# A change to a kernel

A Trainium2 kernel in raw Bass. Each change is traced through the code before it is run; then its result is given, and at the end why.

## The inputs

From the reference program:

~~~python
kernel_name = 'mk_decoder_postln_d1_seqx_r2_cdb7c6'
~~~

The reference program's inputs, by name, type and shape:

~~~text
x: float32 [4, 1024, 512]
ctx_1024: float32 [4, 1024, 512]
L0_attn_wq: float32 [512, 512]
L0_attn_bq: float32 [512]
L0_attn_wk: float32 [512, 512]
L0_attn_bk: float32 [512]
L0_attn_wv: float32 [512, 512]
L0_attn_bv: float32 [512]
L0_attn_wo: float32 [512, 512]
L0_attn_bo: float32 [512]
L0_attn_pw1: float32 [3, 256, 512]
L0_attn_pb1: float32 [3, 256]
L0_attn_pw2: float32 [3, 16, 256]
L0_attn_pb2: float32 [3, 16]
L0_attn_sw1: float32 [256, 512]
L0_attn_sb1: float32 [256]
L0_attn_sw2: float32 [3, 256]
L0_attn_sb2: float32 [3]
L0_xattn_W_Q: float32 [16, 512, 32]
L0_xattn_W_K: float32 [16, 512, 32]
L0_xattn_W_V: float32 [16, 512, 32]
L0_xattn_g_w: float32 [512, 512]
L0_xattn_g_b: float32 [512]
L0_xattn_out_w: float32 [512, 512]
L0_xattn_out_b: float32 [512]
L0_ffn_clip_x: float32 [1]
L0_ffn_clip_down: float32 [1]
L0_ffn_w_gate: float32 [1408, 512]
L0_ffn_w_up: float32 [1408, 512]
L0_ffn_w_down: float32 [512, 1408]
~~~

## The kernel

This version passes the check below. Parts that the changes do not touch are left out, as marked.

~~~python
from contextlib import ExitStack
import numpy as np
import concourse.bass as bass
from concourse import mybir
F32 = mybir.dt.float32
F16 = mybir.dt.float16
BF16 = mybir.dt.bfloat16
ALU = mybir.AluOpType
ACT = mybir.ActivationFunctionType
AXX = mybir.AxisListType.X
P = 128
B, L, D, H, HD = 4, 1024, 512, 16, 32
NT = L // P
I = 1408
IT = I // P
XS = 16.0
WS = 1024.0
US = 1.0 / (XS * WS)
QS = 256.0
EPS = 1e-5
MAGIC = 12582912.0
QMAX = 127.0
SWAP = [i ^ 1 for i in range(32)]
class Queue:
    def __init__(self, sem):
        self.sem, self.n, self.items, self.seen = sem, 0, [], {}
    def wait(self, *tokens):
        need = {}
        for t in tokens:
            if t is not None:
                need[id(t[0])] = max(need.get(id(t[0]), (0, None))[0], t[1]), t[0]
        for k, (v, s) in need.items():
            if self.seen.get(k, 0) < v:
                self.seen[k] = v
                self.items.append(("wait", s, v))
    def run(self, fn, *tokens, inc=True):
        self.wait(*tokens)
        self.items.append(("do", fn, inc))
        if inc:
            self.n += 1
        return (self.sem, self.n)
    def dma(self, dsem, fn, *tokens):
        self.wait(*tokens)
        dsem.n += 16
        self.items.append(("dma", fn, dsem.sem))
        return (dsem.sem, dsem.n)
    def emit(self, eng):
        for it in self.items:
            if it[0] == "wait":
                eng.wait_ge(it[1], it[2])
            elif it[0] == "do":
                ins = it[1](eng)
                if it[2]:
                    ins.then_inc(self.sem, 1)
            else:
                it[1](eng).then_inc(it[2], 16)
class DSem:
    def __init__(self, sem):
        self.sem, self.n = sem, 0
    @property
    def last(self):
        return (self.sem, self.n)
class Ring:
    def __init__(self, bufs):
        self.bufs, self.i, self.free = bufs, -1, [[] for _ in bufs]
    def next(self):
        self.i = (self.i + 1) % len(self.bufs)
        return self.i, self.bufs[self.i], self.free[self.i]
    def release(self, i, *tokens):
        self.free[i] = list(tokens)
class Phase:
    def __init__(self, nc, name):
        self.nc, self.name = nc, name
        self.ctx = ExitStack()
        self.pe, self.act, self.dve, self.pool, self.sp = (
            Queue(self.sem(n)) for n in ("pe", "act", "dve", "pool", "sp"))
        self.ndma = 0
    def sem(self, n):
        return self.ctx.enter_context(self.nc.semaphore(f"{self.name}_{n}"))
    def dsem(self):
        self.ndma += 1
        return DSem(self.sem(f"d{self.ndma}"))
    def sb(self, n, shape, dt):
        return self.ctx.enter_context(self.nc.sbuf_tensor(f"{self.name}_{n}", shape, dt))
    def banks(self, n, k, dt=F32):
        return [self.ctx.enter_context(
            self.nc.psum_tensor(f"{self.name}_{n}{i}", [P, 512 if dt == F32 else 1024], dt)) for i in range(k)]
    def close(self, *last):
        self.sp.wait(*last)
        with self.nc.Block() as block:
            block.sync(self.sp.emit)
            block.scalar(self.act.emit)
            block.vector(self.dve.emit)
            block.gpsimd(self.pool.emit)
            block.tensor(self.pe.emit)
        self.ctx.close()
def spread(main, extra):
    done = 0
    for i, step in enumerate(main):
        step()
        upto = (i + 1) * len(extra) // len(main)
        while done < upto:
            extra[done]()
            done += 1
    for step in extra[done:]:
        step()
def split_weight(ph, src, hi, lo, ready, scale):
    th = ph.act.run(lambda e: e.activation(hi, src, ACT.Copy, scale=scale), *ready)
    tl = ph.dve.run(lambda e: e.scalar_tensor_tensor(lo, src, scale, hi, ALU.mult, ALU.subtract), th)
    return th, tl
def norm_stats(ph, y, st, ag, col, ready):
    t = ph.dve.run(lambda e: e.bn_stats(st[:, col, :], y), *ready)
    return ph.dve.run(lambda e: e.bn_aggr(ag[:, col, :], st[:, col, :]), t)
def norm_scale(ph, ag, sd, rs, n, ready):
    t = ph.act.run(lambda e: e.activation(sd[:, 0:n], ag[:, 0:n, 1], ACT.Sqrt, bias=ph.eps[:, 0:1]), *ready)
    return ph.dve.run(lambda e: e.reciprocal(rs[:, 0:n], sd[:, 0:n]), t)
def load(ph, dst, src, *tokens):
    d = ph.dsem()
    return ph.sp.dma(d, lambda e: e.dma_start(dst, src), *tokens)
def set_eps(ph):
    ph.eps = ph.sb("eps", [P, 1], F32)
    ph.eps_t = ph.pool.run(lambda e: e.memset(ph.eps[:, :], EPS))
def attention_phase(nc, A, x1d):
    ph = Phase(nc, "a")
    pe, act, dve, pool, sp = ph.pe, ph.act, ph.dve, ph.pool, ph.sp
    sb = ph.sb
    set_eps(ph)
# ... lines 128 to 137 left out
    jmask = sb("jmask", [P, 16], F32)
    identb = sb("identb", [P, P], BF16)
    identf = sb("identf", [P, P], F32)
    mqk, mkq = sb("mqk", [P, P], BF16), sb("mkq", [P, P], BF16)
    ones = sb("ones", [P, P], F32)
    Qs = [sb(f"Qs{i}", [P, 4, L], F16) for i in range(2)]
    Ks = [sb(f"Ks{i}", [P, 4, L], F16) for i in range(2)]
    tmp = Ring([sb(f"tmp{i}", [P, 512], F32) for i in range(2)])
    parts = {n: (sb(f"{n}ph", [P, L], F16), sb(f"{n}pl", [P, L], F16)) for n in "qk"}
    V = [sb(f"V{i}", [P, NT, D], F32) for i in range(2)]
    Pr = Ring([sb(f"P{i}", [P, 512], F32) for i in range(6)])
    Oh, Ol = sb("Oh", [P, 4, L], F16), sb("Ol", [P, 4, L], F16)
    rsum, onrm = sb("rsum", [P, 512], F32), sb("onrm", [P, 512], F32)
    nm = sb("nm", [P, 64], F32)
    nm2 = sb("nm2", [P, 32], F32)
    nmT = sb("nmT", [32, P], F16)
    xt = Ring([sb(f"xt{i}", [P, D], F32) for i in range(4)])
    st, ag = sb("st", [P, 4, 6], F32), sb("ag", [P, 4, 2], F32)
    sd, rs = sb("sd", [P, 4], F32), sb("rs", [P, 4], F32)
    xm = sb("xm", [P, 4], F32)
    hpre, hid = sb("hpre", [P, 8], F32), sb("hid", [P, 8], F32)
    lg = sb("lg", [1, 64], F32)
    le = sb("le", [1, 64], F32)
    lm = sb("lm", [1, 8], F32)
    hg = sb("hg", [1, 16], F32)
    gsel, gsc = sb("gsel", [P, 16], F32), sb("gsc", [P, 4], F32)
    qsc, qbi = [sb(f"qsc{i}", [P, 4], F32) for i in range(2)], [sb(f"qbi{i}", [P, 4], F32) for i in range(2)]
    MX, ST, PJ = Ring(ph.banks("mx", 2)), Ring(ph.banks("st", 2)), Ring(ph.banks("pj", 2))
    OB, SB = ph.banks("o", 2)
    xd = A["xT"]
    d_x = ph.dsem()
    def load_x(b, *tokens):
        return sp.dma(d_x, lambda e: e.dma_start(stage[:, :, :], xd[b].rearrange("(k p) t -> p k t", p=P)), *tokens)
    t_x = {0: load_x(0)}
    wst = V[1]
    t_w = {}
    for n, s in (("wq", 0), ("wk", 1)):
        ld = load(ph, wst[:, 4 * s:4 * s + 4, :], A[n].rearrange("(k p) o -> p k o", p=P))
        t_w[n] = split_weight(ph, wst[:, 4 * s:4 * s + 4, :], Wh[n][:, :, :], Wl[n][:, :, :], [ld], WS)
    small = []
    for dst, src in ((sw1[:, :, :], A["sw1T"].rearrange("(k p) c -> p k c", p=P)),
                     (pw1[:, :, :], A["pw1T"].rearrange("(k p) c -> p k c", p=P)),
                     (sw2[:, :, :], A["sw2T"].rearrange("(k p) c -> p k c", p=P)),
                     (pw2[:, :, :], A["pw2T"].rearrange("(k p) c -> p k c", p=P)),
                     (b1[:, :], A["b1"]), (b2[:, :], A["b2"]), (bqk[:, :], A["bqk"]),
                     (bv[:, :], A["bv"].partition_broadcast(P)), (bo[:, :], A["bo"].partition_broadcast(P)),
                     (jmask[:, :], A["c_jmask"]), (identf[:, :], A["c_ident"]), (ones[:, :], A["c_ones"])):
        small.append(load(ph, dst, src))
    cm = xt.bufs
    tc = []
    for i, (dst, src) in enumerate(((identb, A["c_ident"]), (mqk, A["c_mqk"]), (mkq, A["c_mkq"]))):
        ld = load(ph, cm[i][:, 0:P], src)
        tc.append(dve.run(lambda e, d=dst, i=i: e.tensor_copy(d[:, :], cm[i][:, 0:P]), ld))
    for i in range(3):
        xt.release(i, tc[i])
    for i in range(2):
        tk = dve.run(lambda e, i=i: e.memset(Ks[i][96:97, :, :], 1.0))
    tc.append(tk)
    for n, s in (("wv", 0), ("wo", 1)):
        ld = load(ph, wst[:, 4 * s:4 * s + 4, :], A[n].rearrange("(k p) o -> p k o", p=P), *t_w[("wq", "wk")[s]])
        t_w[n] = split_weight(ph, wst[:, 4 * s:4 * s + 4, :], Wh[n][:, :, :], Wl[n][:, :, :], [ld], WS)
    t_wst = [t_w["wv"], t_w["wo"]]
    state = {"xfree": [], "split": {}, "V": {}, "Vfree": [[], [t for p in t_wst for t in p]],
             "gate": {}, "stack": {}, "sfree": [[], []], "qkfree": {"q": [], "k": []}, "neg": {},
             "Ofree": {0: [], 1: []}, "O": {}, "obfree": [], "nfree": [], "outs": [], "xmT": {}}
    def split_x(b):
        def go():
            red = dve.run(lambda e: e.tensor_reduce(xm[:, :], stage[:, :, :], AXX, ALU.add), t_x[b],
                          *state["xmT"].get(b - 1, []))
            toks = []
            for k in range(4):
                th = act.run(lambda e, k=k: e.activation(xh[:, k, :], stage[:, k, :], ACT.Copy, scale=XS),
                             t_x[b], *state["xfree"])
                tl = dve.run(lambda e, k=k: e.scalar_tensor_tensor(
                    xl[:, k, :], stage[:, k, :], XS, xh[:, k, :], ALU.mult, ALU.subtract), th)
                toks += [th, tl]
            state["split"][b] = toks
            state["xm"] = red
            if b + 1 < B:
                t_x[b + 1] = load_x(b + 1, *toks, red)
        return go
    def policy(b):
        def go():
            i, pb, free = PJ.next()
            for c in range(8):
                w, c0 = (sw1, c * 128) if c < 2 else (pw1, (c - 2) * 128)
                for k in range(4):
                    t = pe.run(lambda e, w=w, c0=c0, c=c, k=k: e.matmul(
                        pb[:, c:c + 1], w[:, k, c0:c0 + 128], xm[:, k:k + 1], start=(k == 0), stop=(k == 3)),
                        state["xm"], *free, *small, inc=(c == 7 and k == 3))
            state["xmT"][b] = [t]
            t = dve.run(lambda e: e.scalar_tensor_tensor(
                hpre[:, :], pb[:, 0:8], 1.0 / L, b1[:, :], ALU.mult, ALU.add), t)
            t = act.run(lambda e: e.activation(hid[:, :], hpre[:, :], ACT.Gelu), t)
            for h2 in range(2):
                pe.run(lambda e, h2=h2: e.matmul(pb[0:1, 64:67], hid[:, h2:h2 + 1], sw2[:, h2, :],
                                                 start=(h2 == 0), stop=(h2 == 1)), t, inc=False)
            for p in range(3):
                for h2 in range(2):
                    tm = pe.run(lambda e, p=p, h2=h2: e.matmul(
                        pb[0:1, 67 + 16 * p:83 + 16 * p], hid[:, 2 + 2 * p + h2:3 + 2 * p + h2],
                        pw2[:, 2 * p + h2, :], start=(h2 == 0), stop=(h2 == 1)), t, inc=(p == 2 and h2 == 1))
            t = dve.run(lambda e: e.tensor_tensor(lg[:, 0:51], pb[0:1, 64:115], b2[:, :], ALU.add), tm)
            t = dve.run(lambda e: e.tensor_reduce(lm[:, 0:1], lg[:, 0:3], AXX, ALU.max), t)
            t = dve.run(lambda e: e.tensor_reduce(
                lm[:, 1:4], lg[:, 3:51].rearrange("a (p h) -> a p h", p=3), AXX, ALU.max), t)
            t = dve.run(lambda e: e.tensor_scalar(le[:, 0:3], lg[:, 0:3], lm[:, 0:1], None, ALU.subtract), t)
            for p in range(3):
                t = dve.run(lambda e, p=p: e.tensor_scalar(
                    le[:, 3 + 16 * p:19 + 16 * p], lg[:, 3 + 16 * p:19 + 16 * p], lm[:, 1 + p:2 + p], None,
                    ALU.subtract), t)
            t = act.run(lambda e: e.activation(lg[:, 0:51], le[:, 0:51], ACT.Exp), t)
            t = dve.run(lambda e: e.tensor_reduce(lm[:, 4:5], lg[:, 0:3], AXX, ALU.add), t)
            t = dve.run(lambda e: e.tensor_reduce(
                lm[:, 5:8], lg[:, 3:51].rearrange("a (p h) -> a p h", p=3), AXX, ALU.add), t)
            t = dve.run(lambda e: e.reciprocal(lm[:, 0:4], lm[:, 4:8]), t)
            t = dve.run(lambda e: e.tensor_tensor(le[:, 0:3], lg[:, 0:3], lm[:, 1:4], ALU.mult), t)
            t = dve.run(lambda e: e.tensor_scalar(le[:, 0:3], le[:, 0:3], lm[:, 0:1], None, ALU.mult), t)
            t = dve.run(lambda e: e.tensor_scalar(hg[:, :], lg[:, 3:19], le[:, 0:1], None, ALU.mult), t)
            for p in (1, 2):
                t = dve.run(lambda e, p=p: e.scalar_tensor_tensor(
                    hg[:, :], lg[:, 3 + 16 * p:19 + 16 * p], le[:, p:p + 1], hg[:, :], ALU.mult, ALU.add), t)
            t = pe.run(lambda e: e.matmul(pb[:, 128:144], ones[0:1, :], hg[:, :], start=True, stop=True), t)
            t = dve.run(lambda e: e.tensor_tensor(gsel[:, :], pb[:, 128:144], jmask[:, :], ALU.mult), t)
            PJ.release(i, t)
            t = dve.run(lambda e: e.tensor_reduce(
                gsc[:, :], gsel[:, :].rearrange("p (g j) -> p g j", g=4), AXX, ALU.add), t)
            c = HD ** -0.5
            s = b % 2
            t = dve.run(lambda e: e.tensor_scalar(qsc[s][:, :], gsc[:, :], US * c, None, ALU.mult), t)
            t = dve.run(lambda e: e.scalar_tensor_tensor(
                qbi[s][:, :], gsc[:, :], c, bqk[:, 0:4], ALU.mult, ALU.mult), t)
            state["gate"][b] = t
        return go
    def mm3(out, a, ah, al, bh, bl, ready, sl):
        n = 0
        for k in range(4):
            for u, v in ((ah, bh), (al, bh), (ah, bl)):
                t = pe.run(lambda e, u=u, v=v, k=k, n=n: e.matmul(
                    out, *sl(u, v, k), start=(n == 0), stop=(n == 11)), *ready, inc=(n == 11))
                n += 1
        return t
    def vproj(b, t):
        def go():
            i, pb, free = PJ.next()
            tm = mm3(pb[:, :], None, xh, xl, Wh["wv"], Wl["wv"],
                     [*free, *state["split"][b], *t_w["wv"]],
                     lambda u, v, k: (u[:, k, t * P:(t + 1) * P], v[:, k, :]))
            v = V[b % 2]
            tv = dve.run(lambda e: e.scalar_tensor_tensor(v[:, t, :], pb[:, :], US, bv[:, :], ALU.mult, ALU.add),
                         tm, *small, *state["Vfree"][b % 2])
            PJ.release(i, tv)
            state["V"].setdefault(b, []).append(tv)
            state["lastproj"] = tm
        return go
    stacks = []
    d_stack = [[ph.dsem() for _ in range(2)] for _ in range(2)]
    def qkproj(b, g, n, hf):
        u = b * 4 + g
        s = u % 2
        w = "w" + n
        hi, lo = parts[n]
        def go():
            i, pb, free = PJ.next()
            tm = mm3(pb[:, :], None, Wh[w], Wl[w], xh, xl, [*free, *state["split"][b], *t_w[w]],
                     lambda p, q, k: (p[:, k, g * P:(g + 1) * P], q[:, k, hf * 512:(hf + 1) * 512]))
            state["lastproj"] = tm
            ti, tb, tfree = tmp.next()
            if n == "q":
                sc, bi, dep = qsc[b % 2][:, g:g + 1], qbi[b % 2][:, g:g + 1], [state["gate"][b]]
            else:
                sc, bi, dep = US, bqk[:, 4 + g:5 + g], small
            t = act.run(lambda e: e.activation(tb[:, :], pb[:, :], ACT.Identity, bias=bi, scale=sc), tm, *dep, *tfree)
            PJ.release(i, t)
            cs = slice(hf * 512, (hf + 1) * 512)
            th = pool.run(lambda e: e.tensor_copy(hi[:, cs], tb[:, :]), t, *state["qkfree"][n])
            tl = dve.run(lambda e: e.tensor_tensor(lo[:, cs], tb[:, :], hi[:, cs], ALU.subtract), th,
                         *state["qkfree"][n])
            tmp.release(ti, tl)
            if hf == 1:
                dst = (Qs if n == "q" else Ks)[s]
                ds = d_stack[s][n == "k"]
                rows = (hi, lo, hi) if n == "q" else (hi, hi, lo)
                def stack():
                    for r, src in enumerate(rows):
                        for j in range(4):
                            td = sp.dma(ds, lambda e, r=r, j=j, src=src: e.dma_start(
                                dst[32 * r:32 * r + 32, j, :], src[32 * j:32 * j + 32, :]), th, tl,
                                *state["sfree"][s])
                    state["qkfree"][n] = [td]
                    state["stack"].setdefault(u, []).append(td)
                stacks.append(stack)
        return go
    def maxpass(b, g):
        u = b * 4 + g
        s = u % 2
        steps = []
        marks = []
        def piece(j, qt, hf):
            def go():
                i, pb, free = MX.next()
                n = min(512, (qt + 1) * P - hf * 512)
                diag = qt // 4 == hf
                t = pe.run(lambda e: e.matmul(pb[:, 0:n], Qs[s][0:96, j, qt * P:(qt + 1) * P],
                                              Ks[s][0:96, j, hf * 512:hf * 512 + n], start=True, stop=not diag),
                           *free, *state["stack"][u], inc=not diag)
                if diag:
                    t = pe.run(lambda e: e.matmul(pb[:, n - P:n], identb[:, :], mqk[:, :], start=False, stop=True),
                               *tc)
                col = (j * 8 + qt) * 2 + hf
                t = dve.run(lambda e: e.tensor_reduce(nm[:, col:col + 1], pb[:, 0:n], AXX, ALU.max), t,
                            *state["nfree"])
                MX.release(i, t)
                if hf == 0 and qt < 4:
                    t = dve.run(lambda e: e.tensor_copy(nm[:, col + 1:col + 2], nm[:, col:col + 1]), t)
                marks.append(t)
            return go
        def finish():
            t = dve.run(lambda e: e.tensor_reduce(
                nm2[:, :], nm[:, :].rearrange("p (a c) -> p a c", c=2), AXX, ALU.max), marks[-1], *state["nfree"])
            i, pb, free = PJ.next()
            tm = pe.run(lambda e: e.transpose(pb[0:32, 0:P], nm2[:, :], identf[:, :]), t, *free, *small)
            ta = act.run(lambda e: e.activation(nmT[:, :], pb[0:32, 0:P], ACT.Copy, scale=-1.0), tm,
                         *([state["neg"][u - 1]] if u else []))
            PJ.release(i, ta)
            state["nfree"] = [tm]
            state["neg"][u] = sp.dma(d_neg, lambda e: e.dma_start(Qs[s][96:97, :, :], nmT[:, :]), ta)
        for j in range(4):
            for qt in range(8):
                for hf in range(1 + qt // 4):
                    steps.append(piece(j, qt, hf))
        steps.append(finish)
        return steps
    d_neg = ph.dsem()
    def core(b, g, qb):
        u = b * 4 + g
        s = u % 2
        v = V[b % 2]
        todo = [(j, kt) for j in range(4) for kt in range(4 * (qb + 1))]
        held = []
        last = []
        def first(j, kt):
            i, pb, free = ST.next()
            off = max(0, kt * P - qb * 512)
            diag = kt >= 4 * qb
            t = pe.run(lambda e: e.matmul(pb[:, off:512], Ks[s][0:97, j, kt * P:(kt + 1) * P],
                                          Qs[s][0:97, j, qb * 512 + off:(qb + 1) * 512], start=True, stop=not diag),
                       *free, *state["stack"][u], state["neg"][u], inc=not diag)
            if diag:
                t = pe.run(lambda e: e.matmul(pb[:, off:off + P], identb[:, :], mkq[:, :], start=False, stop=True))
            pi, p, pfree = Pr.next()
            ta = act.run(lambda e: e.activation(p[:, off:512], pb[:, off:512], ACT.Exp), t, *pfree)
            ST.release(i, ta)
            held.append((j, kt, off, pi, p, ta))
        def second():
            j, kt, off, pi, p, ta = held.pop(0)
            end = kt == 4 * qb + 3
            h = g * 4 + j
            pe.run(lambda e: e.matmul(OB[32 * j:32 * j + 32, off:512], v[:, kt, h * HD:(h + 1) * HD], p[:, off:512],
                                      start=(kt == 0), stop=end), ta, *state["V"][b], *state["obfree"], inc=False)
            t = pe.run(lambda e: e.matmul(SB[32 * j:32 * j + 32, off:512], ones[:, 0:32], p[:, off:512],
                                          start=(kt == 0), stop=end))
            Pr.release(pi, t)
            last[:] = [t]
        def step(n):
            def go():
                first(*todo[n])
                if len(held) > 2:
                    second()
                if n == len(todo) - 1:
                    while held:
                        second()
                    finish()
            return go
        def finish():
            cs = slice(qb * 512, (qb + 1) * 512)
            t = dve.run(lambda e: e.reciprocal(rsum[:, :], SB[:, :]), *last)
            t = dve.run(lambda e: e.scalar_tensor_tensor(onrm[:, :], OB[:, :], XS, rsum[:, :], ALU.mult, ALU.mult), t,
                        *state.get("onfree", []))
            state["obfree"] = [t]
            th = pool.run(lambda e: e.tensor_copy(Oh[:, g, cs], onrm[:, :]), t, *state["Ofree"][qb])
            tl = pool.run(lambda e: e.tensor_tensor(Ol[:, g, cs], onrm[:, :], Oh[:, g, cs], ALU.subtract), th)
            state["onfree"] = [tl]
            state["O"].setdefault((b, qb), []).append(tl)
            if qb == 1:
                state["sfree"][s] = last[:]
                if g == 3:
                    state["Vfree"][b % 2] = last[:]
        return [step(n) for n in range(len(todo))]
    xres = A["x"]
    d_xt = [ph.dsem() for _ in range(4)]
    d_out = [ph.dsem() for _ in range(4)]
    def wo_half(b, qb):
        tiles = []
        def tile(k):
            def go():
                t = qb * 4 + k
                r0 = b * L + t * P
                yi, y, yfree = xt.next()
                tl = sp.dma(d_xt[yi], lambda e: e.dma_start(y[:, :], xres[r0:r0 + P, :]), *yfree)
                ty = pool.run(lambda e: e.tensor_tensor(y[:, :], y[:, :], bo[:, :], ALU.add), tl, *small)
                i, pb, free = PJ.next()
                tm = mm3(pb[:, :], None, Oh, Ol, Wh["wo"], Wl["wo"], [*free, *state["O"][(b, qb)], *t_w["wo"]],
                         lambda p, q, kk: (p[:, kk, t * P:(t + 1) * P], q[:, kk, :]))
                state["Ofree"][qb] = [tm]
                ty = dve.run(lambda e: e.scalar_tensor_tensor(y[:, :], pb[:, :], US, y[:, :], ALU.mult, ALU.add),
                             tm, ty)
                PJ.release(i, ty)
                ts = norm_stats(ph, y[:, :], st, ag, k, [ty])
                tiles.append((yi, y, r0, ts))
                if k == 3:
                    tr = norm_scale(ph, ag, sd, rs, 4, [ts, ph.eps_t])
                    for kk, (yi2, y2, r2, _) in enumerate(tiles):
                        tn = dve.run(lambda e, kk=kk, y2=y2: e.tensor_scalar(
                            y2[:, :], y2[:, :], ag[:, kk, 0:1], rs[:, kk:kk + 1], ALU.subtract, ALU.mult), tr)
                        to = sp.dma(d_out[yi2], lambda e, y2=y2, r2=r2: e.dma_start(x1d[r2:r2 + P, :], y2[:, :]), tn)
                        xt.release(yi2, to)
            return go
        return [tile(k) for k in range(4)]
    units = [(b, g) for b in range(B) for g in range(4)]
    def stage_a(n):
        if n >= len(units):
            return []
        b, g = units[n]
        steps = []
        if g == 0:
            steps += [split_x(b), policy(b)] + [vproj(b, t) for t in range(NT)]
        steps += [qkproj(b, g, n2, hf) for n2 in "kq" for hf in range(2)]
        if g == 3:
            steps.append(lambda: state.__setitem__("xfree", [state["lastproj"]]))
        return steps
    def flush():
        while stacks:
            stacks.pop(0)()
    def stage_b(n):
        return maxpass(*units[n]) if n < len(units) else []
    for f in stage_a(0) + [flush] + stage_a(1) + [flush] + stage_b(0):
        f()
    for n, (b, g) in enumerate(units):
        pre = wo_half(b - 1, 0) + wo_half(b - 1, 1) if g == 0 and b > 0 else []
        bg = stage_b(n + 1) + stage_a(n + 2)
        k = len(bg) // 3
        spread(core(b, g, 0), pre + bg[:k])
        spread(core(b, g, 1), bg[k:])
        flush()
    for f in wo_half(B - 1, 0) + wo_half(B - 1, 1):
        f()
    ph.close(*[d.last for d in d_out])
def retention_phase(nc, A, x1d, x2d, amax):
    ph = Phase(nc, "r")
    pe, act, dve, pool, sp = ph.pe, ph.act, ph.dve, ph.pool, ph.sp
    sb = ph.sb
    set_eps(ph)
    names = ("WK", "WV", "WQ", "gw", "ow")
    Wh = {n: sb(f"{n}h", [P, 4, D], F16) for n in names}
    Wl = {n: sb(f"{n}l", [P, 4, D], F16) for n in names}
    cosQ, sinQ = sb("cosQ", [P, L], F32), sb("sinQ", [P, L], F32)
    cosK, sinK = sb("cosK", [P, NT, 32], F32), sb("sinK", [P, NT, 16], F32)
    Dm = sb("Dm", [P, H, P], F32)
    qd, kd, gC, blk = (sb(n, [P, 512], F32) for n in ("qd", "kd", "gC", "blk"))
    bones, identf = sb("bones", [P, P], F32), sb("identf", [P, P], F32)
    gb, ob = sb("gb", [P, 4], F32), sb("ob", [P, D], F32)
    wsum = sb("wsum", [P, 64], F32)
    cst = Ring([sb(f"cst{i}", [P, 4, P], F32) for i in range(2)])
    cth = Ring([(sb(f"cth{i}", [P, 4, P], F16), sb(f"ctl{i}", [P, 4, P], F16)) for i in range(2)])
    m1 = Ring([sb(f"m1{i}", [P, D], F32) for i in range(2)])
    m2 = Ring([sb(f"m2{i}", [P, D], F32) for i in range(2)])
    kdr = Ring([sb(f"kdr{i}", [P, D], F32) for i in range(2)])
    kTh, kTl = sb("kTh", [P, 4, L], F16), sb("kTl", [P, 4, L], F16)
    V = sb("V", [P, NT, D], F32)
    S = sb("S", [P, NT, D], F32)
    kvm = sb("kvm", [P, D], F32)
    xrow = Ring([sb(f"xrow{i}", [P, D], F32) for i in range(2)])
    xTh, xTl = sb("xTh", [P, 4, 512], F16), sb("xTl", [P, 4, 512], F16)
    shf = sb("shf", [P, 512], F32)
    qdec = Ring([sb(f"qdec{i}", [P, 512], F32) for i in range(2)])
    qh, ql = sb("qh", [P, 512], F16), sb("ql", [P, 512], F16)
    Qb = Ring([(sb(f"Qbh{i}", [P, 4, 512], F16), sb(f"Qbl{i}", [P, 4, 512], F16)) for i in range(2)])
    AD = Ring([sb(f"AD{i}", [P, 512], F32) for i in range(2)])
    sq, sdv, gate = sb("sq", [P, 512], F32), sb("sdv", [P, 512], F32), sb("gate", [P, 512], F32)
    zh, zl = sb("zh", [P, 4, 512], F16), sb("zl", [P, 4, 512], F16)
    yt = Ring([sb(f"yt{i}", [P, D], F32) for i in range(4)])
    st, ag = sb("st", [P, 4, 6], F32), sb("ag", [P, 4, 2], F32)
    sd, rs = sb("sd", [P, 4], F32), sb("rs", [P, 4], F32)
    PJ = Ring(ph.banks("pj", 3))
    TR = Ring(ph.banks("tr", 1))
    AB = Ring(ph.banks("ab", 2))
    RT = Ring(ph.banks("rt", 1))
    VB = Ring(ph.banks("vb", 1))
    wst = Ring([V[:, 0:4, :], V[:, 4:8, :]])
    t_w = {}
    for n in names:
        i, w, free = wst.next()
        t = load(ph, w, A[n].rearrange("(k p) o -> p k o", p=P), *free)
        if n == "WV":
            wv = w.rearrange("p k (h e) -> p (k h) e", e=HD)
            t = dve.run(lambda e: e.tensor_reduce(wsum[:, :], wv, AXX, ALU.add), t)
            t = dve.run(lambda e: e.scalar_tensor_tensor(
                wv, wsum[:, :].unsqueeze(2).broadcast_to([P, 64, HD]), -1.0 / HD, wv, ALU.mult, ALU.add), t)
        t_w[n] = split_weight(ph, w, Wh[n][:, :, :], Wl[n][:, :, :], [t], WS)
        wst.release(i, *t_w[n])
    t_v = [t for f in wst.free for t in f]
    c = [load(ph, dst, src) for dst, src in (
        (cosQ[:, :], A["c_cosQ"]), (sinQ[:, :], A["c_sinQ"]),
        (cosK[:, :, :], A["c_cosK"].rearrange("(t p) d -> p t d", p=P)),
        (sinK[:, :, :], A["c_sinK"].rearrange("(t p) d -> p t d", p=P)),
        (Dm[:, :, :], A["c_D"]), (qd[:, :], A["c_qd"]), (kd[:, :], A["c_kd"]), (gC[:, :], A["c_gC"]),
        (blk[:, :], A["c_blk"]), (bones[:, :], A["c_bones"]), (identf[:, :], A["c_ident"]),
        (gb[:, :], A["gb"]), (ob[:, :], A["ob"].partition_broadcast(P)))]
    z = [pool.run(lambda e, q=q: e.memset(q[:, :, :], 0.0)) for pair in Qb.bufs for q in pair]
    for i in range(2):
        Qb.release(i, *z)
    state = {"V": {}, "kT": {}, "S": {}, "vfree": t_v, "kTfree": [], "Sfree": [], "xTfree": [], "zfree": [],
             "qhfree": [], "sfree": [], "gfree": [], "outs": [], "kvfree": []}
    d_ct = [ph.dsem() for _ in range(2)]
    def mm3(out, ah, al, bh, bl, ready, sl):
        n = 0
        for k in range(4):
            for u, v in ((ah, bh), (al, bh), (ah, bl)):
                t = pe.run(lambda e, u=u, v=v, k=k, n=n: e.matmul(
                    out, *sl(u, v, k), start=(n == 0), stop=(n == 11)), *ready, inc=(n == 11))
                n += 1
        return t
    def kv_tile(b, t):
        def go():
            ci, cs, cfree = cst.next()
            tl = sp.dma(d_ct[ci], lambda e: e.dma_start(
                cs[:, :, :], A["ctxT"][b, :, t * P:(t + 1) * P].rearrange("(k p) t -> p k t", p=P)), *cfree)
            hi_, (ch, cl), hfree = cth.next()
            th = act.run(lambda e: e.activation(ch[:, :, :], cs[:, :, :], ACT.Copy, scale=XS), tl, *hfree)
            tlo = dve.run(lambda e: e.scalar_tensor_tensor(cl[:, :, :], cs[:, :, :], XS, ch[:, :, :],
                                                           ALU.mult, ALU.subtract), th)
            cst.release(ci, tlo)
# ... lines 571 to 631 left out
    d_out = [ph.dsem() for _ in range(4)]
    def xT_tile(b, hf, k):
        def go():
            r0 = b * L + hf * 512 + k * P
            xi, xr, xfree = xrow.next()
            tl = sp.dma(d_xr[xi], lambda e: e.dma_start(xr[:, :], x1d[r0:r0 + P, :]), *xfree)
            ri, tr, rfree = TR.next()
            for f in range(4):
                tt = pe.run(lambda e, f=f: e.transpose(tr[:, f * P:(f + 1) * P], xr[:, f * P:(f + 1) * P],
                                                       identf[:, :]), tl, *rfree, *c, inc=(f == 3))
            xrow.release(xi, tt)
            tr3 = tr[:, :].rearrange("p (g s) -> p g s", g=4)
            ks = slice(k * P, (k + 1) * P)
            th = act.run(lambda e: e.activation(xTh[:, :, ks], tr3, ACT.Copy, scale=XS), tt, *state["xTfree"])
            tl = dve.run(lambda e: e.scalar_tensor_tensor(xTl[:, :, ks], tr3, XS, xTh[:, :, ks],
                                                          ALU.mult, ALU.subtract), th, *state["xTfree"])
            TR.release(ri, tl)
            state["xT"] = tl
        return go
    def group(b, hf, g):
        gs = slice(g * P, (g + 1) * P)
        ts = slice(hf * 512, (hf + 1) * 512)
        box = {}
# ... lines 655 to 682 left out
        def gating():
            i, pb, free = PJ.next()
            tm = mm3(pb[:, :], Wh["gw"], Wl["gw"], xTh, xTl, [*free, state["xT"], *t_w["gw"]],
                     lambda u, v, k: (u[:, k, gs], v[:, k, :]))
            state["xTlast"] = tm
            t = act.run(lambda e: e.activation(gate[:, :], pb[:, :], ACT.Silu, bias=gb[:, g:g + 1], scale=US), tm,
                        *c, *state["gfree"])
            PJ.release(i, t)
            box["gate"] = t
# ... lines 692 to 723 left out
        def finish():
            Qb.release(box["qi"], box[3][3])
            qdec.release(box["di"], box["ret"])
            rb = box["rb"]
            t = act.run(lambda e: e.activation(sq[:, :], rb[:, :], ACT.Square), box["ret"], *state.get("sqfree", []))
            vi, vb, vfree = VB.next()
            tm = pe.run(lambda e: e.matmul(vb[:, :], bones[:, :], sq[:, :], start=True, stop=True), t, *vfree, *c)
            state["sqfree"] = [tm]
            t = act.run(lambda e: e.activation(sdv[:, :], vb[:, :], ACT.Sqrt, bias=ph.eps[:, 0:1]), tm, ph.eps_t,
                        *state["gfree"])
            VB.release(vi, t)
            t = dve.run(lambda e: e.reciprocal(sdv[:, :], sdv[:, :]), t)
            t = dve.run(lambda e: e.scalar_tensor_tensor(sdv[:, :], rb[:, :], XS, sdv[:, :], ALU.mult, ALU.mult), t)
            RT.release(box["ri"], t)
            t = pool.run(lambda e: e.tensor_tensor(sdv[:, :], sdv[:, :], gate[:, :], ALU.mult), t, box["gate"])
            th = pool.run(lambda e: e.tensor_copy(zh[:, g, :], sdv[:, :]), t, *state["zfree"])
            tz = pool.run(lambda e: e.tensor_tensor(zl[:, g, :], sdv[:, :], zh[:, g, :], ALU.subtract), th)
            state["gfree"] = [tz]
            state["z"] = tz
        return ([query, gating, lambda: scores(0), lambda: scores(1)]
                + [f for cc in range(4) for f in ((lambda cc=cc: retain(cc)),)
                   + (((lambda cc=cc: scores(cc + 2)),) if cc < 2 else ())] + [finish])
    def out_half(b, hf):
        tiles = []
        def tile(k):
            def go():
                r0 = b * L + hf * 512 + k * P
                yi, y, yfree = yt.next()
                tl = sp.dma(d_yt[yi], lambda e: e.dma_start(y[:, :], x1d[r0:r0 + P, :]), *yfree)
                ty = pool.run(lambda e: e.tensor_tensor(y[:, :], y[:, :], ob[:, :], ALU.add), tl, *c)
                i, pb, free = PJ.next()
                tm = mm3(pb[:, :], zh, zl, Wh["ow"], Wl["ow"], [*free, state["z"], *t_w["ow"]],
                         lambda u, v, kk: (u[:, kk, k * P:(k + 1) * P], v[:, kk, :]))
                state["zfree"] = [tm]
                ty = dve.run(lambda e: e.scalar_tensor_tensor(y[:, :], pb[:, :], US, y[:, :], ALU.mult, ALU.add),
                             tm, ty)
                PJ.release(i, ty)
                ts = norm_stats(ph, y[:, :], st, ag, k, [ty])
                tiles.append((yi, y, r0))
                if k == 3:
                    tr = norm_scale(ph, ag, sd, rs, 4, [ts, ph.eps_t])
                    for kk, (yi2, y2, r2) in enumerate(tiles):
                        tn = dve.run(lambda e, kk=kk, y2=y2: e.tensor_scalar(
                            y2[:, :], y2[:, :], ag[:, kk, 0:1], rs[:, kk:kk + 1], ALU.subtract, ALU.mult), tr)
                        to = sp.dma(d_out[yi2], lambda e, y2=y2, r2=r2: e.dma_start(x2d[r2:r2 + P, :], y2[:, :]), tn)
                        ta = dve.run(lambda e, y2=y2, r2=r2: e.tensor_reduce(
                            amax[:, r2 // P:r2 // P + 1], y2[:, :], AXX, ALU.max, apply_absolute_value=True), tn)
                        yt.release(yi2, to, ta)
# ... lines 772 to 776 left out
        for hf in range(2):
# ... lines 778 to 787 left out
def ffn_phase(nc, A, x2d, hd, amax, out):
    ph = Phase(nc, "f")
    pe, act, dve, pool, sp = ph.pe, ph.act, ph.dve, ph.pool, ph.sp
    sb = ph.sb
    set_eps(ph)
    NB, KEEP = B * L // 512, 5
# ... lines 794 to 798 left out
    identb, identf, ones = sb("identb", [P, P], BF16), sb("identf", [P, P], F32), sb("ones", [P, P], F32)
# ... lines 800 to 809 left out
    st, ag = sb("st", [P, 4, 6], F32), sb("ag", [P, 4, 2], F32)
    sd, rs = sb("sd", [P, 4], F32), sb("rs", [P, 4], F32)
    PJ = Ring(ph.banks("pj", 6))
# ... lines 813 to 816 left out
    ti = dve.run(lambda e: e.tensor_copy(identb[:, :], identf[:, :]), c[0])
    def quant(src, tmpbuf, dst, r, ready, wfree=()):
        t = dve.run(lambda e: e.tensor_scalar(tmpbuf, src, r, QMAX, ALU.mult, ALU.min), *ready)
        t = dve.run(lambda e: e.tensor_scalar(tmpbuf, tmpbuf, -QMAX - 1.0, MAGIC, ALU.max, ALU.add), t)
        return act.run(lambda e: e.activation(dst, tmpbuf, ACT.Copy, bias=-MAGIC), t, *wfree)
    def weight(name, buf, buf2, rows, cols, dst, col0, dstT):
        src = A[name].rearrange("(t p) c -> p t c", p=P)
        nt, nc_ = rows // P, cols // P
# ... lines 825 to 827 left out
        cs = slice(col0, col0 + nt)
# ... lines 829 to 858 left out
    t_sig = dve.run(lambda e: e.reciprocal(scr[:, 4:6], scr[:, 2:4]), t)
    def top(src, k, *ready):
        t = dve.run(lambda e: e.tensor_reduce(scr[:, 10 + k:11 + k], src, AXX, ALU.max), *ready)
        i, pb, free = PJ.next()
        t = pe.run(lambda e: e.transpose(pb[0:1, 0:P], scr[:, 10 + k:11 + k], identf[:, :]), t, *free, *c)
        t = dve.run(lambda e: e.tensor_reduce(one[:, 0:1], pb[0:1, 0:P], AXX, ALU.max), t)
        t = pe.run(lambda e: e.matmul(pb[:, 256:257], ones[0:1, :], one[:, 0:1], start=True, stop=True), t)
        t = dve.run(lambda e: e.scalar_tensor_tensor(
            scr[:, 6 + k:7 + k], scr[:, 4 + k:5 + k], 1.0 / QMAX, pb[:, 256:257], ALU.mult, ALU.mult), t, t_sig)
        PJ.release(i, t)
        return dve.run(lambda e: e.reciprocal(scr[:, 8 + k:9 + k], scr[:, 6 + k:7 + k]), t)
# ... lines 870 to 881 left out
    for n, blk in enumerate(order):
# ... lines 883 to 902 left out
        hbuf = hs[bi]
        prev = [spilled[m] for m in spilled if place[m] == bi] + list(wait_w.get(bi, []))
        place[blk] = bi
        hts = []
# ... lines 907 to 931 left out
    i, pb, free = PJ.next()
# ... lines 933 to 955 left out
        for lo in range(0, IT, 4):
# ... lines 957 to 987 left out
def flat(h):
    return h[:, :, :].rearrange("p a b -> p (a b)")
def build(nc, A, out):
    x1d = nc.dram_tensor("x1_scratch", [B * L, D], F32, kind="Internal").ap()
    x2d = nc.dram_tensor("x2_scratch", [B * L, D], F32, kind="Internal").ap()
    hd = nc.dram_tensor("h_scratch", [3, P, IT, 512], F32, kind="Internal").ap()
    with nc.sbuf_tensor("amax", [P, 32], F32) as amax:
        attention_phase(nc, A, x1d)
        retention_phase(nc, A, x1d, x2d, amax)
        ffn_phase(nc, A, x2d, hd, amax, out)
def constants():
# ... lines 999 to 1002 left out
    scale = base[None, :].astype(np.float64) ** power[:, None].astype(np.float64)
# ... lines 1004 to 1018 left out
    neg = -1e30
    return {
# ... lines 1021 to 1024 left out
        "c_cosQ": np.tile(cq, (4, 1)), "c_sinQ": np.tile(sq, (4, 1)),
# ... lines 1026 to 1030 left out
        "c_blk": np.tile(blk, (1, 4)), "c_bones": blk / HD,
    }
def kernel(**inputs):
# ... lines 1034 to 1057 left out
    A = {}
    feed = {}
    for n, t in arrays.items():
        feed[f"in_{n}"] = t
        A[n] = nc.dram_tensor(f"in_{n}", t.shape, mybir.dt.from_np(t.dtype), kind="ExternalInput").ap()
    out = nc.dram_tensor("out_0", (B * L, D), F32, kind="ExternalOutput").ap()
# ... lines 1064 to 1067 left out
~~~

## The check

Each version is built for the chip and then run in the instruction-level simulator with its race detector on. The run must end, and the outputs must be finite and agree with the reference within bounds. A version can fail by a data race, a semaphore race, a deadlock, NaN or inf, wrong values, a read of memory that it has not written, or a refusal by the build. The simulator fills memory that was never written with NaN and refuses most reads of bytes that still belong to an earlier tile.

## Change 1, to the kernel above

~~~diff
--- before.py
+++ after.py
@@ -104,6 +104,9 @@
             done += 1
     for step in extra[done:]:
         step()
+def merge(a, b):
+    out = [((i + 0.5) / len(x), n, f) for n, x in enumerate((a, b)) for i, f in enumerate(x)]
+    return [f for _, _, f in sorted(out, key=lambda v: v[:2])]
 def split_weight(ph, src, hi, lo, ready, scale):
     th = ph.act.run(lambda e: e.activation(hi, src, ACT.Copy, scale=scale), *ready)
     tl = ph.dve.run(lambda e: e.scalar_tensor_tensor(lo, src, scale, hi, ALU.mult, ALU.subtract), th)
@@ -147,7 +150,8 @@
     V = [sb(f"V{i}", [P, NT, D], F32) for i in range(2)]
     Pr = Ring([sb(f"P{i}", [P, 512], F32) for i in range(6)])
     Oh, Ol = sb("Oh", [P, 4, L], F16), sb("Ol", [P, 4, L], F16)
-    rsum, onrm = sb("rsum", [P, 512], F32), sb("onrm", [P, 512], F32)
+    osb, ssb = sb("osb", [P, 512], F32), sb("ssb", [P, 512], F32)
+    rinv = sb("rinv", [P, 16], F32)
     nm = sb("nm", [P, 64], F32)
     nm2 = sb("nm2", [P, 32], F32)
     nmT = sb("nmT", [32, P], F16)
@@ -162,7 +166,8 @@
     hg = sb("hg", [1, 16], F32)
     gsel, gsc = sb("gsel", [P, 16], F32), sb("gsc", [P, 4], F32)
     qsc, qbi = [sb(f"qsc{i}", [P, 4], F32) for i in range(2)], [sb(f"qbi{i}", [P, 4], F32) for i in range(2)]
-    MX, ST, PJ = Ring(ph.banks("mx", 2)), Ring(ph.banks("st", 2)), Ring(ph.banks("pj", 2))
+    ST, PJ = Ring(ph.banks("st", 3)), Ring(ph.banks("pj", 3))
+    MX = PJ
     OB, SB = ph.banks("o", 2)
     xd = A["xT"]
     d_x = ph.dsem()
@@ -191,14 +196,17 @@
     for i in range(3):
         xt.release(i, tc[i])
     for i in range(2):
-        tk = dve.run(lambda e, i=i: e.memset(Ks[i][96:97, :, :], 1.0))
+        dve.run(lambda e, i=i: e.memset(Qs[i][96:128, :, :], 0.0))
+        tk = dve.run(lambda e, i=i: e.memset(Ks[i][96:128, :, :], 0.0))
+        tk = dve.run(lambda e, i=i: e.memset(Ks[i][96:97, :, :], 1.0), tk)
+    tk = dve.run(lambda e: e.memset(nm[:, :], -3e38), tk)
     tc.append(tk)
     for n, s in (("wv", 0), ("wo", 1)):
         ld = load(ph, wst[:, 4 * s:4 * s + 4, :], A[n].rearrange("(k p) o -> p k o", p=P), *t_w[("wq", "wk")[s]])
         t_w[n] = split_weight(ph, wst[:, 4 * s:4 * s + 4, :], Wh[n][:, :, :], Wl[n][:, :, :], [ld], WS)
     t_wst = [t_w["wv"], t_w["wo"]]
     state = {"xfree": [], "split": {}, "V": {}, "Vfree": [[], [t for p in t_wst for t in p]],
-             "gate": {}, "stack": {}, "sfree": [[], []], "qkfree": {"q": [], "k": []}, "neg": {},
+             "gate": {}, "stack": {}, "sfree": [[[]] * 4, [[]] * 4], "qkfree": {"q": [], "k": []}, "neg": {},
              "Ofree": {0: [], 1: []}, "O": {}, "obfree": [], "nfree": [], "outs": [], "xmT": {}}
     def split_x(b):
         def go():
@@ -290,7 +298,7 @@
             state["V"].setdefault(b, []).append(tv)
             state["lastproj"] = tm
         return go
-    stacks = []
+    stacks = {}
     d_stack = [[ph.dsem() for _ in range(2)] for _ in range(2)]
     def qkproj(b, g, n, hf):
         u = b * 4 + g
@@ -315,19 +323,26 @@
                          *state["qkfree"][n])
             tmp.release(ti, tl)
             if hf == 1:
-                dst = (Qs if n == "q" else Ks)[s]
-                ds = d_stack[s][n == "k"]
-                rows = (hi, lo, hi) if n == "q" else (hi, hi, lo)
-                def stack():
-                    for r, src in enumerate(rows):
-                        for j in range(4):
-                            td = sp.dma(ds, lambda e, r=r, j=j, src=src: e.dma_start(
-                                dst[32 * r:32 * r + 32, j, :], src[32 * j:32 * j + 32, :]), th, tl,
-                                *state["sfree"][s])
-                    state["qkfree"][n] = [td]
-                    state["stack"].setdefault(u, []).append(td)
-                stacks.append(stack)
+                stacks[(u, n)] = (th, tl)
         return go
+    def stack(u, j):
+        s = u % 2
+        for n, all_, rows in (("k", Ks, "hhl"), ("q", Qs, "hlh")):
+            if (u, n) not in stacks:
+                continue
+            for r, c in enumerate(rows):
+                src = parts[n][c == "l"]
+                td = sp.dma(d_stack[s][n == "q"], lambda e, r=r, src=src, dst=all_[s]: e.dma_start(
+                    dst[32 * r:32 * r + 32, j, :], src[32 * j:32 * j + 32, :]), *stacks[(u, n)],
+                    *state["sfree"][s][j])
+            state["qkfree"][n] = [td]
+            state["stack"][(u, n)] = td
+    late = []
+    def tick():
+        for x in late:
+            x[0] -= 1
+        while late and late[0][0] < 0:
+            late.pop(0)[1]()
     def maxpass(b, g):
         u = b * 4 + g
         s = u % 2
@@ -340,7 +355,7 @@
                 diag = qt // 4 == hf
                 t = pe.run(lambda e: e.matmul(pb[:, 0:n], Qs[s][0:96, j, qt * P:(qt + 1) * P],
                                               Ks[s][0:96, j, hf * 512:hf * 512 + n], start=True, stop=not diag),
-                           *free, *state["stack"][u], inc=not diag)
+                           *free, state["stack"][(u, "k")], state["stack"][(u, "q")], inc=not diag)
                 if diag:
                     t = pe.run(lambda e: e.matmul(pb[:, n - P:n], identb[:, :], mqk[:, :], start=False, stop=True),
                                *tc)
@@ -348,8 +363,6 @@
                 t = dve.run(lambda e: e.tensor_reduce(nm[:, col:col + 1], pb[:, 0:n], AXX, ALU.max), t,
                             *state["nfree"])
                 MX.release(i, t)
-                if hf == 0 and qt < 4:
-                    t = dve.run(lambda e: e.tensor_copy(nm[:, col + 1:col + 2], nm[:, col:col + 1]), t)
                 marks.append(t)
             return go
         def finish():
@@ -380,11 +393,14 @@
             i, pb, free = ST.next()
             off = max(0, kt * P - qb * 512)
             diag = kt >= 4 * qb
-            t = pe.run(lambda e: e.matmul(pb[:, off:512], Ks[s][0:97, j, kt * P:(kt + 1) * P],
-                                          Qs[s][0:97, j, qb * 512 + off:(qb + 1) * 512], start=True, stop=not diag),
-                       *free, *state["stack"][u], state["neg"][u], inc=not diag)
+            t = pe.run(lambda e: e.matmul(pb[:, off:512], Ks[s][:, j, kt * P:(kt + 1) * P],
+                                          Qs[s][:, j, qb * 512 + off:(qb + 1) * 512], start=True, stop=not diag),
+                       *free, state["neg"][u], inc=not diag)
             if diag:
                 t = pe.run(lambda e: e.matmul(pb[:, off:off + P], identb[:, :], mkq[:, :], start=False, stop=True))
+            if kt == 7:
+                state["sfree"][s][j] = [t]
+                stack(u + 2, j)
             pi, p, pfree = Pr.next()
             ta = act.run(lambda e: e.activation(p[:, off:512], pb[:, off:512], ACT.Exp), t, *pfree)
             ST.release(i, ta)
@@ -401,8 +417,9 @@
             last[:] = [t]
         def step(n):
             def go():
+                tick()
                 first(*todo[n])
-                if len(held) > 2:
+                if len(held) > 3:
                     second()
                 if n == len(todo) - 1:
                     while held:
@@ -411,18 +428,37 @@
             return go
         def finish():
             cs = slice(qb * 512, (qb + 1) * 512)
-            t = dve.run(lambda e: e.reciprocal(rsum[:, :], SB[:, :]), *last)
-            t = dve.run(lambda e: e.scalar_tensor_tensor(onrm[:, :], OB[:, :], XS, rsum[:, :], ALU.mult, ALU.mult), t,
-                        *state.get("onfree", []))
-            state["obfree"] = [t]
-            th = pool.run(lambda e: e.tensor_copy(Oh[:, g, cs], onrm[:, :]), t, *state["Ofree"][qb])
-            tl = pool.run(lambda e: e.tensor_tensor(Ol[:, g, cs], onrm[:, :], Oh[:, g, cs], ALU.subtract), th)
-            state["onfree"] = [tl]
-            state["O"].setdefault((b, qb), []).append(tl)
-            if qb == 1:
-                state["sfree"][s] = last[:]
-                if g == 3:
-                    state["Vfree"][b % 2] = last[:]
+            ts = act.run(lambda e: e.activation(ssb[:, :], SB[:, :], ACT.Copy), *last, *state.get("ssfree", []))
+            to = act.run(lambda e: e.activation(osb[:, :], OB[:, :], ACT.Copy, scale=XS), *state.get("onfree", []))
+            state["obfree"] = [to]
+            box = {}
+            def sums():
+                i, pb, free = PJ.next()
+                for c in range(4):
+                    t = pe.run(lambda e, c=c: e.transpose(pb[:, c * P:(c + 1) * P], ssb[:, c * P:(c + 1) * P],
+                                                          identf[:, :]), ts, *free, *small, inc=(c == 3))
+                t = dve.run(lambda e: e.reciprocal(
+                    rinv[:, :], pb[:, :].rearrange("p (n r) -> p n r", r=32)[:, :, 0]), t)
+                PJ.release(i, t)
+                box["t"] = dve.run(lambda e: e.tensor_copy(
+                    ssb[:, :].rearrange("p (n r) -> p n r", r=32),
+                    rinv[:, :].unsqueeze(2).broadcast_to([P, 16, 32])), t)
+            def norm():
+                i, pb, free = PJ.next()
+                for c in range(4):
+                    t = pe.run(lambda e, c=c: e.transpose(pb[:, c * P:(c + 1) * P], ssb[:, c * P:(c + 1) * P],
+                                                          identf[:, :]), box["t"], *free, inc=(c == 3))
+                state["ssfree"] = [t]
+                t = dve.run(lambda e: e.tensor_tensor(osb[:, :], osb[:, :], pb[:, :], ALU.mult), t, to)
+                PJ.release(i, t)
+                th = pool.run(lambda e: e.tensor_copy(Oh[:, g, cs], osb[:, :]), t, *state["Ofree"][qb])
+                tl = pool.run(lambda e: e.tensor_tensor(Ol[:, g, cs], osb[:, :], Oh[:, g, cs], ALU.subtract), th)
+                state["onfree"] = [tl]
+                state["O"].setdefault((b, qb), []).append(tl)
+            late.append([2, sums])
+            late.append([5, norm])
+            if qb == 1 and g == 3:
+                state["Vfree"][b % 2] = last[:]
         return [step(n) for n in range(len(todo))]
     xres = A["x"]
     d_xt = [ph.dsem() for _ in range(4)]
@@ -433,6 +469,8 @@
             def go():
                 t = qb * 4 + k
                 r0 = b * L + t * P
+                while len(state["O"][(b, qb)]) < 4:
+                    tick()
                 yi, y, yfree = xt.next()
                 tl = sp.dma(d_xt[yi], lambda e: e.dma_start(y[:, :], xres[r0:r0 + P, :]), *yfree)
                 ty = pool.run(lambda e: e.tensor_tensor(y[:, :], y[:, :], bo[:, :], ALU.add), tl, *small)
@@ -466,20 +504,24 @@
         if g == 3:
             steps.append(lambda: state.__setitem__("xfree", [state["lastproj"]]))
         return steps
-    def flush():
-        while stacks:
-            stacks.pop(0)()
     def stage_b(n):
         return maxpass(*units[n]) if n < len(units) else []
-    for f in stage_a(0) + [flush] + stage_a(1) + [flush] + stage_b(0):
+    for n in range(2):
+        for f in stage_a(n):
+            f()
+        for j in range(4):
+            stack(n, j)
+    for f in stage_b(0):
         f()
     for n, (b, g) in enumerate(units):
-        pre = wo_half(b - 1, 0) + wo_half(b - 1, 1) if g == 0 and b > 0 else []
-        bg = stage_b(n + 1) + stage_a(n + 2)
+        pre = [wo_half(b - 1, 0), wo_half(b - 1, 1)] if g == 0 and b > 0 else [[], []]
+        bg = stage_b(n + 1)
         k = len(bg) // 3
-        spread(core(b, g, 0), pre + bg[:k])
+        early = pre[0] + stage_a(n + 2) + pre[1]
+        spread(core(b, g, 0), early + bg[:k] if len(early) > 8 else merge(early, bg[:k]))
         spread(core(b, g, 1), bg[k:])
-        flush()
+    for _ in range(8):
+        tick()
     for f in wo_half(B - 1, 0) + wo_half(B - 1, 1):
         f()
     ph.close(*[d.last for d in d_out])
~~~

### Trace

1. The hunks, in order.
- `merge` is a new helper that interleaves two lists.
- `rsum`, `onrm` become `osb`, `ssb` (same bytes); `rinv` [P,16] F32 is new.
- The banks `mx` 2, `st` 2, `pj` 2 become `st` 3, `pj` 3, with `MX = PJ`.
- New memsets cover `Qs[96:128]`, `Ks[96:128]` and `nm`.
- `sfree` becomes one list per head j.
- `stacks` becomes a dict; `stack(u, j)` issues three DMAs per tensor; `late` and `tick` are new.
- In `maxpass`, waits are keyed by `(u, n)`; the copy into `nm` column `col+1` is gone.
- `first` contracts over 128 rows, drops the stack wait, and calls `stack(u + 2, j)` at `kt == 7`.
- Up to four tiles may be held.
- `finish` is split into ACT copies plus late `sums` and `norm`.
- `wo_half` ticks until four O tokens exist.
- The driver is reordered and `flush` removed.

2. Space. `osb`, `ssb` replace two 2 KiB buffers, so SBUF grows by 64 bytes. The visible buffers (`Qs`, `Ks` 32 KiB, `V` 32, `Pr` 12, `Oh`, `Ol` 16 and so on) plus the weights, staging and split inputs implied by their uses come to about 205 of the roughly 208 KiB; the declarations in lines 128 to 137 are left out, so only a 64-byte growth on an allocation that fits is established. PSUM is 3 + 3 + 2 = 8 banks, exactly the limit.

3. Does the 128-row contraction read unwritten rows? `e.memset(Qs[i][96:128, :, :], 0.0)` and the same for `Ks` write 96 to 127, then `Ks[i][96:97]` gets 1.0 after waiting on `tk`. Stack DMAs fill 0 to 95 and `d_neg` fills `Qs` row 96. The final `tk`, from the `nm` memset, is later on DVE and joins `tc`. The first `maxpass` piece (qt=0, hf=0) is diagonal, so PE waits on `*tc`; the negation goes PE transpose, ACT `nmT`, then SP DMA, so it follows the memset of row 96. Rows 97 to 127 contribute 0 × 0. Every row has an ordered writer.

4. Is the removed `nm` copy replaced? Columns `col+1` for qt<4 now hold -3e38, written once; only qt≥4 has hf=1, so nothing overwrites them. The pair maximum is the real column. The first DVE reduce waits on a PE result that follows `tc`. The values agree.

5. Stack reuse. For u=0, s=0, core qb=1, j=0: at kt=7 `diag` is true, so t is the incremented `mkq` matmul. `state["sfree"][s][j] = [t]`, then `stack(2, 0)` waits on it. Is anything of head j in `Qs[0]` read later by unit 0? `todo` finishes all kt of one j before the next, qb=0 came before, and `maxpass(0)` earlier still. The Trainium skill's TensorE page says matmuls start and complete in program order, so t covers them all.

6. Is `(2, n)` in `stacks` by then? `stage_a(n + 2)` is wholly inside `early`, and `spread` drains its extras during core(b, g, 0), while kt=7 exists only in qb=1. It is present. At u=14 and 15 the key is absent and `continue` runs. `maxpass(n+1)` is traced in iteration n; its four `stack` calls were in core n-1, or in the prologue for units 0 and 1. So `state["stack"][(u, "k")]` is the token after all 12 DMAs.

7. Can the shared `d_stack` semaphore be met by other increments? Each wait is for a full total: 192 after unit 0 on `d_stack[0][...]`, 384 after unit 2, 1536 after unit 14. The DMA page warns that DMAs sharing a semaphore make intermediate values meaningless, but no intermediate value is waited on. Unit u+2's increments need PE past kt=7 of unit u, after PE's own wait, and need `th`, `tl` of `qkproj(u+2)`, which follow the Pool and DVE `qkfree` waits of `qkproj(u+1)`. Waits precede the next increments.

8. Is `parts` overwritten early? `qkproj(u+3)` is traced in core u+1, after `stack(u+2, 3)` set `qkfree` to the last DMA. The prologue likewise finishes `stack(0, 3)` before `stage_a(1)`. Safe.

9. `first` loses `*state["stack"][u]`. PE already waited on it in `maxpass(u)`, and `state["neg"][u]` remains. The next `d_neg` DMA goes through a PE transpose later than that wait, so its increment cannot race either.

10. The merged ring. Each user, `piece`, `finish` in `maxpass`, `policy`, `vproj`, `qkproj`, `sums`, `norm`, calls `next` and `release` inside one closure, with no `tick` between. In `wo_half` the ticks precede `PJ.next()`. Therefore each `free` list names the previous reader. For `ST`, three banks are released by `ta`. `Pr` holds six; four held at most leaves every reused slot released.

11. The new `finish`. ACT `ts` waits on `last`, the final SB matmul; `to` follows it on ACT and reads OB. PE's next OB write waits on `obfree = [to]`, which also covers the earlier `ts`, because the PSUM page states strict FIFO for ScalarE. Is the whole of each bank written? kt=0 has off=0 for both qb and each j owns 32 partitions, so 128 × 512 is full.

12. Are the sums laid out correctly? `sums` transposes four 128-column blocks: column c·128+32j+r carries the sum for head j. `[:, :, 0]` on n=16 picks index 4c+j; `reciprocal` gives 16 values, broadcast over r into `ssb`. The second transposes restore row 32j+r, column c·128+q. The DVE product has one PSUM input, `pb`, and Pool reads only SBUF, `osb` and `Oh`. Operands are legal.

13. Are `ssb`, `osb`, `rinv` reused safely? The DVE write of `ssb` follows PE's read through `t`; the next `ts` waits on `ssfree`, the PE token of `norm`; the next `to` waits on `onfree`, the Pool reader. Those state entries must exist before the next `finish`. Counter 2 fires on the third tick, 5 on the sixth; the shortest gap is 16 steps, so both run. The next `rinv` write depends through ACT and PE on the prior `norm`, after DVE's read.

14. `Oh`, `Ol`. `norm` for (b,0,0) is traced in core(b,0,1), after both `wo_half(b-1, ·)` were drained, so `Ofree` is current. Does the tick loop end? At core(b,0,0) the missing `(b-1, 1)` token sits in `late`, three others exist, and ticks pop it. The end gives eight ticks against six needed. No KeyError and no endless loop.

15. Deadlock. SP now has DMAs blocked on PE inside a core. Every token waited on belongs to an item traced earlier, and each queue emits in trace order, so no cycle forms. At n=14 `early` is empty and `merge` gives the 16 pieces; at n=15 both lists are empty, which `spread` accepts. `xfree` and `Vfree` are set before their users, at g=1 and at the prior batch's last core.

16. Weighing: no fault was found. The riskiest access is the early overwrite of `Qs`, `Ks` per head, closed by `state["sfree"][s][j] = [t]` ahead of `stack(u + 2, j)`. The unseen declarations leave a little doubt. The forecast is a pass.

Verdict before the run: it passes the check (chance of passing: 88 in 100).

### Result

The version passed the check.

## Why change 1 passed

A near version read memory that it had not written, or went out of bounds:

~~~text
RuntimeError: Attempt to read data for sbuf tensor a_Oh (id: 52) accessed memory that's uninitialized
~~~

From that version to this one:

~~~diff
--- before.py
+++ after.py
@@ -470,4 +470,6 @@
                 t = qb * 4 + k
                 r0 = b * L + t * P
+                while len(state["O"][(b, qb)]) < 4:
+                    tick()
                 yi, y, yfree = xt.next()
                 tl = sp.dma(d_xt[yi], lambda e: e.dma_start(y[:, :], xres[r0:r0 + P, :]), *yfree)
@@ -513,8 +515,8 @@
         f()
     for n, (b, g) in enumerate(units):
-        pre = wo_half(b - 1, 0) + wo_half(b - 1, 1) if g == 0 and b > 0 else []
+        pre = [wo_half(b - 1, 0), wo_half(b - 1, 1)] if g == 0 and b > 0 else [[], []]
         bg = stage_b(n + 1)
         k = len(bg) // 3
-        early = pre + stage_a(n + 2)
+        early = pre[0] + stage_a(n + 2) + pre[1]
         spread(core(b, g, 0), early + bg[:k] if len(early) > 8 else merge(early, bg[:k]))
         spread(core(b, g, 1), bg[k:])
~~~

The split of `finish` makes the writes of `Oh` and `Ol` late: `late.append([5, norm])` runs `norm` on the sixth `tick`. For g=3, qb=1 of batch b-1 those ticks fall in `core(b, 0, 0)`, where the tiles of `wo_half(b - 1, 1)` are also traced.

That core has 16 steps and 28 extras: 8 tiles, 4 of `stage_a`, 16 of `bg`. With `early = pre + stage_a(n + 2)` the fifth extra, the first tile of the second half, is traced in step 3, after three ticks. `state["O"][(b, qb)]` then holds three tokens, and PE reads g=3 of `Oh` ahead of its writer. That fits the message naming `a_Oh` as uninitialized; batch 0 is the likely place, since the message does not give the tile.

With `early = pre[0] + stage_a(n + 2) + pre[1]` that tile is the ninth extra, in step 6, after that step's `tick()` has traced `norm`. `while len(state["O"][(b, qb)]) < 4` enforces the same thing without the count. By count either edit alone suffices there (not run separately). The rule, that a reader must be traced after its writer's token exists, comes from the code; the message shows its breach.

The trace in hindsight. The forecast was right. Step 14 decided it: it found the late `Oh` write and the loop that waits for four tokens. It did not count the interleaving: the second half's first tile comes in step 6, when the sixth tick has already run, so the loop has nothing left to do there. Step 2's "about 205" KiB rests on left-out declarations; the build's acceptance settles the space. The run found no fault in the `nm` fill, the shared `d_stack` waits or the merged `PJ` ring; that is a simulator result and says nothing of a chip.

To carry over. When a producer is deferred by a step counter, count at which step each consumer is traced, and check that a token list read at trace time already holds every producer's token.
